# Retimed slot schedule of the macaron kernel: early norms for the first tiles, shorter softmax chain, and new start and tail placement of the output projection and second FFN

A Trainium2 kernel in Tile, reviewed for correctness before it was run.

## The reference

~~~python
import numpy as np
import jax
import jax.numpy as jnp
def _softmax(x, axis=-1):
    return jax.nn.softmax(x, axis=axis)
def _gelu(x):
    return jax.nn.gelu(x, approximate=True)
def _silu(x):
    return jax.nn.silu(x)
def _sigmoid(x):
    return jax.nn.sigmoid(x)
def _layernorm(x, axis=-1, eps=1e-05):
    m = jnp.mean(x, axis=axis, keepdims=True)
    v = jnp.var(x, axis=axis, keepdims=True)
    return (x - m) / jnp.sqrt(v + eps)
def _scatter_add(tgt, idx, src, axis=0):
    return tgt.at[idx].add(src)
def _segment_sum(src, seg, n):
    return jax.ops.segment_sum(src, seg, n)
kernel_name = 'mk_macaron_d1_jaxref_r2_50e679'
def setup_inputs(seed: int=0):
    np.random.seed(seed)
    _w = jnp.asarray
    def _L0_attn_setup():
        import jax, jax.numpy as jnp
        import numpy as np
        DIM = 512
        HEADS = 16
        HEAD_DIM = DIM // HEADS
        K = 13
        NS = K // 2
        SCALE = HEAD_DIM ** (-0.5)
        key = jax.random.key(seed)
        ks = jax.random.split(key, 5)
        B, L = (2, 2048)
        x = jax.random.normal(ks[0], (B, L, DIM), jnp.float32)
        qkv_w = jax.random.normal(ks[1], (3 * DIM, DIM), jnp.float32) * 0.02
        qkv_b = jnp.zeros((3 * DIM,), jnp.float32)
        rpb = jax.random.normal(ks[2], (HEADS, 2 * K - 1), jnp.float32) * 0.02
        proj_w = jax.random.normal(ks[3], (DIM, DIM), jnp.float32) * 0.02
        proj_b = jnp.zeros((DIM,), jnp.float32)
        return dict(x=x, qkv_w=qkv_w, qkv_b=qkv_b, rpb=rpb, proj_w=proj_w, proj_b=proj_b)
    _L0_attn_in = _L0_attn_setup()
    def _L0_ffn_setup():
        import jax, jax.numpy as jnp
        import numpy as np
        BLOCK_SIZE = 32
        FP6_E2M3_MAX = 7.5
        def _build_fp6_e2m3_grid():
            vals = set()
            for bits in range(64):
                s = bits >> 5 & 1
                e = bits >> 3 & 3
                m = bits & 7
                v = m / 8.0 if e == 0 else (1.0 + m / 8.0) * 2.0 ** (e - 1)
                vals.add(-v if s else v)
            return np.array(sorted(vals), dtype=np.float32)
        _GRID = jnp.asarray(_build_fp6_e2m3_grid())
        def _nearest_on_grid(x, grid):
            idx = jnp.clip(jnp.searchsorted(grid, x), 0, grid.shape[0] - 1)
            idx_lo = jnp.maximum(idx - 1, 0)
            v_hi = grid[idx]
            v_lo = grid[idx_lo]
            return jnp.where(jnp.abs(x - v_lo) <= jnp.abs(x - v_hi), v_lo, v_hi)
        def _mx_quantize(t, eps=1e-30):
            rows, K = t.shape
            blocks = t.reshape(rows, K // BLOCK_SIZE, BLOCK_SIZE)
            scales = jnp.maximum(jnp.max(jnp.abs(blocks), axis=-1) / FP6_E2M3_MAX, eps)
            q = _nearest_on_grid(blocks / scales[..., None], _GRID)
            return (q, scales)
        key = jax.random.key(seed)
        k1, k2, k3 = jax.random.split(key, 3)
        x = jax.random.normal(k1, (8, 4096, 512), dtype=jnp.float32)
        weight = jax.random.normal(k2, (512, 512), dtype=jnp.float32) * 0.02
        bias = jax.random.normal(k3, (512,), dtype=jnp.float32) * 0.02
        return {'x': x, 'weight': weight, 'bias': bias}
    _L0_ffn_in = _L0_ffn_setup()
    _d = {'L0_attn_x': _L0_attn_in['x'], 'L0_attn_qkv_w': _L0_attn_in['qkv_w'], 'L0_attn_qkv_b': _L0_attn_in['qkv_b'], 'L0_attn_rpb': _L0_attn_in['rpb'], 'L0_attn_proj_w': _L0_attn_in['proj_w'], 'L0_attn_proj_b': _L0_attn_in['proj_b'], 'L0_ffn_weight': _L0_ffn_in['weight'], 'L0_ffn_bias': _L0_ffn_in['bias']}
    _x0 = _d['L0_attn_x']
    _d['L0_attn_x'] = jax.random.normal(jax.random.fold_in(jax.random.key(seed), 1), (4, 4096, 512), dtype=_x0.dtype)
    del _x0
    return _d
def reference(L0_attn_x, L0_attn_qkv_w, L0_attn_qkv_b, L0_attn_rpb, L0_attn_proj_w, L0_attn_proj_b, L0_ffn_weight, L0_ffn_bias):
    def _L0_attn_ref(x, qkv_w, qkv_b, rpb, proj_w, proj_b):
        import jax, jax.numpy as jnp
        import numpy as np
        DIM = 512
        HEADS = 16
        HEAD_DIM = DIM // HEADS
        K = 13
        NS = K // 2
        SCALE = HEAD_DIM ** (-0.5)
        B, L, C = x.shape
        qkv = (x @ qkv_w.T + qkv_b).reshape(B, L, 3, HEADS, HEAD_DIM).transpose(2, 0, 3, 1, 4)
        q, k, v = (qkv[0] * SCALE, qkv[1], qkv[2])
        i = jnp.arange(L)
        ni = jnp.clip(i - NS, 0, L - K)
        pi = NS + jnp.where(i < NS, NS - i, 0) + jnp.where(i + NS >= L, L - i - 1 - NS, 0)
        j = jnp.arange(K)
        nbr = ni[:, None] + j[None, :]
        bidx = pi[:, None] + j[None, :]
        kg = k[:, :, nbr, :]
        vg = v[:, :, nbr, :]
        attn = jnp.einsum('bhld,bhlkd->bhlk', q, kg) + rpb[:, bidx][None]
        attn = jax.nn.softmax(attn, axis=-1)
        out = jnp.einsum('bhlk,bhlkd->bhld', attn, vg)
        out = out.transpose(0, 2, 1, 3).reshape(B, L, C)
        return out @ proj_w.T + proj_b
    def _L0_ffn_ref(x, weight, bias):
        import jax, jax.numpy as jnp
        import numpy as np
        BLOCK_SIZE = 32
        FP6_E2M3_MAX = 7.5
        def _build_fp6_e2m3_grid():
            vals = set()
            for bits in range(64):
                s = bits >> 5 & 1
                e = bits >> 3 & 3
                m = bits & 7
                v = m / 8.0 if e == 0 else (1.0 + m / 8.0) * 2.0 ** (e - 1)
                vals.add(-v if s else v)
            return np.array(sorted(vals), dtype=np.float32)
        _GRID = jnp.asarray(_build_fp6_e2m3_grid())
        def _nearest_on_grid(x, grid):
            idx = jnp.clip(jnp.searchsorted(grid, x), 0, grid.shape[0] - 1)
            idx_lo = jnp.maximum(idx - 1, 0)
            v_hi = grid[idx]
            v_lo = grid[idx_lo]
            return jnp.where(jnp.abs(x - v_lo) <= jnp.abs(x - v_hi), v_lo, v_hi)
        def _mx_quantize(t, eps=1e-30):
            rows, K = t.shape
            blocks = t.reshape(rows, K // BLOCK_SIZE, BLOCK_SIZE)
            scales = jnp.maximum(jnp.max(jnp.abs(blocks), axis=-1) / FP6_E2M3_MAX, eps)
            q = _nearest_on_grid(blocks / scales[..., None], _GRID)
            return (q, scales)
        batch_shape = x.shape[:-1]
        in_features = x.shape[-1]
        x2 = x.astype(jnp.float32).reshape(-1, in_features)
        w2 = weight.astype(jnp.float32)
        xq, xs = _mx_quantize(x2)
        wq, ws = _mx_quantize(w2)
        xd = (xq * xs[..., None]).reshape(x2.shape)
        wd = (wq * ws[..., None]).reshape(w2.shape)
        out = xd @ wd.T + bias
        return out.reshape(*batch_shape, -1)
    x = L0_attn_x
    x = x + 0.5 * _L0_ffn_ref(_layernorm(x, axis=-1), L0_ffn_weight, L0_ffn_bias)
    x = x + _L0_attn_ref(_layernorm(x, axis=-1), L0_attn_qkv_w, L0_attn_qkv_b, L0_attn_rpb, L0_attn_proj_w, L0_attn_proj_b)
    x = x + 0.5 * _L0_ffn_ref(_layernorm(x, axis=-1), L0_ffn_weight, L0_ffn_bias)
    return x
_drawn_inputs = setup_inputs
def setup_inputs(seed=0):
    import zlib
    import numpy as np
    out = dict(_drawn_inputs(seed))
    spreads = {'L0_attn_qkv_b': (0.0, 0.1), 'L0_attn_proj_b': (0.0, 0.1)}
    factors = {'L0_attn_rpb': 48.072, 'L0_ffn_bias': 3.017}
    for name, (base, spread) in spreads.items():
        noise = np.random.default_rng([zlib.crc32(name.encode()), seed]).standard_normal(out[name].shape)
        drawn = base * np.exp(spread * noise) if base else spread * noise
        out[name] = jnp.asarray(drawn.astype(out[name].dtype))
    for name, factor in factors.items():
        out[name] = (out[name] * factor).astype(out[name].dtype)
    return out
~~~

## The kernel before

This version passed the check below.

~~~python
from contextlib import ExitStack
import concourse.bass as bass
import concourse.tile as tile
from concourse import mybir
from concourse.masks import make_identity
from concourse._compat import with_exitstack
F32 = mybir.dt.float32
F16 = mybir.dt.float16
BF16 = mybir.dt.bfloat16
I32 = mybir.dt.int32
F8 = mybir.dt.float8e4
AF = mybir.ActivationFunctionType
ALU = mybir.AluOpType
AX = mybir.AxisListType
PSUM = bass.MemoryType.PSUM
DRAM = bass.MemoryType.DRAM
P = 128
HEADS = 16
NK = 13
NS = NK // 2
QN = 30
KN = QN + NK - 1
QR = 32
KV = 3 * KN
GROUP = 4
GT = GROUP * P
MAXB = 18
PSB = 6
RING = 8 * P
QB = 32
Q_MAX = 7.5
Q_EPS = 1e-30
LN_EPS = 1e-5
F8_SCALE = 64.0
BELOW_ONE = 1.0 - 2.0 ** -24
MASKED = -1e38
XS = 4.0
PS = 1024.0
QO, KO, VO, PO, FO = 0, 512, 1024, 1536, 2048
@with_exitstack
def macaron_kernel(
    ctx: ExitStack,
    tc: tile.TileContext,
    x: bass.AP,
    qkv_w: bass.AP,
    qkv_b: bass.AP,
    rpb: bass.AP,
    proj_w: bass.AP,
    proj_b: bass.AP,
    ffn_w: bass.AP,
    ffn_b: bass.AP,
    out: bass.AP,
):
    nc = tc.nc
    n_batch, length, dim = x.shape
    xf = x.rearrange("b l c -> (b l) c")
    of = out.rearrange("b l c -> (b l) c")
    KC = dim // P
    D = dim // HEADS
    NB = dim // QB
    NREL = 2 * NK - 1
    NT = n_batch * length // P
    NG = length // GT
    QSCALE = D ** -0.5
    assert D == QB == 32 and KC == 4 and rpb.shape == (HEADS, NREL) and length % GT == 0
    const = ctx.enter_context(tc.tile_pool(name="const", bufs=1))
    dram = ctx.enter_context(tc.tile_pool(name="dram", bufs=2, space=DRAM))
    ps_m = ctx.enter_context(tc.tile_pool(name="ps_m", bufs=3, space=PSUM))
    ps_s = ctx.enter_context(tc.tile_pool(name="ps_s", bufs=1, space=PSUM))
    ps_v = ctx.enter_context(tc.tile_pool(name="ps_v", bufs=1, space=PSUM))
    xp = ctx.enter_context(tc.tile_pool(name="xp", bufs=20))
    yp = ctx.enter_context(tc.tile_pool(name="yp", bufs=1))
    sm = ctx.enter_context(tc.tile_pool(name="sm", bufs=2))
    q8p = ctx.enter_context(tc.tile_pool(name="q8p", bufs=1))
    hlp = ctx.enter_context(tc.tile_pool(name="hlp", bufs=1))
    xtp = ctx.enter_context(tc.tile_pool(name="xtp", bufs=3))
    x2p = ctx.enter_context(tc.tile_pool(name="x2p", bufs=2))
    vtp = ctx.enter_context(tc.tile_pool(name="vtp", bufs=2))
    ident = const.tile([P, P], F32, name="ident")
    make_identity(nc, ident)
    nudge = const.tile([P, 1], F32, name="nudge")
    nc.gpsimd.memset(nudge, -(2.0 ** -28) * (1 + 2.0 ** -10))
    least = const.tile([P, 2 * NB], F32, name="least")
    nc.vector.memset(least, F8_SCALE * XS * Q_EPS)
    p_scale = const.tile([P, MAXB], F32, name="p_scale")
    nc.vector.memset(p_scale, PS)
    minus_half = const.tile([P, 2], F32, name="minus_half")
    nc.gpsimd.memset(minus_half, -0.5)
    wt = const.tile([P, 2, KC, 5 * dim], F16, name="wt")
    half_ffn_b = const.tile([P, dim], F32, name="half_ffn_b")
    after_b = const.tile([P, dim], F32, name="after_b")
    qk_b = const.tile([P, 2, KC], F32, name="qk_b")
    coef = const.tile([P, 4], F32, name="coef")
    cf, cp, alpha = coef[:, 0:1], coef[:, 1:2], coef[:, 2:3]
    table = const.tile([P, 3, KC, KN], F32, name="table")
    halo = const.tile([P, KC, 2, 2, KN], F16, name="halo")
    def bc(t, n):
        return t.unsqueeze(2).to_broadcast([t.shape[0], t.shape[1], n])
    def blocks(t):
        return t.rearrange("p (n q) -> p n q", q=QB)
    def tie_to_lower(t):
        nc.vector.scalar_tensor_tensor(t, t, BELOW_ONE, t, ALU.mult, ALU.min)
        ti = t.bitcast(I32)
        nc.vector.tensor_scalar(ti, ti, 1, None, ALU.bitwise_or)
    def product(pm, lhs, rhs):
        n = 0
        for a, b in ((0, 1), (1, 0), (0, 0)):
            for c in range(KC):
                nc.tensor.matmul(
                    pm, lhs(a, c), rhs(b, c), start=(n == 0), stop=(n == 3 * KC - 1)
                )
                n += 1
    slots = {}
    def begin(slot, stage, rank=5):
        slots.setdefault(slot, []).append((rank, stage))
    def run_slot(slot):
        for _, stage in sorted(slots.pop(slot, ()), key=lambda e: e[0]):
            for n, rank in stage:
                begin(slot + n, stage, rank)
                break
    xs, ys = {}, {}
    def load(t):
        xs[t] = xp.tile([P, dim], F32, tag="x", name=f"x{t}")
        nc.sync.dma_start(out=xs[t], in_=xf[t * P : (t + 1) * P, :])
    def statistics(t, which, mv):
        st = sm.tile([P, 6], F32, tag=f"st{which}", name=f"st{which}_{t}")
        nc.vector.bn_stats(st, xs[t])
        nc.vector.bn_aggr(mv, st)
    def factors(t, which, mv, n=1):
        rs = sm.tile([P, n], F32, tag=f"rs{which}{n}", name=f"rs{which}_{t}")
        nc.gpsimd.tensor_scalar(
            rs, mv[:, :n, 1], XS ** -2, LN_EPS * XS ** -2, ALU.mult, ALU.add
        )
        nc.gpsimd.tensor_tensor(rs, rs, minus_half[:, :n], ALU.pow)
        nb = sm.tile([P, n], F32, tag=f"nb{which}{n}", name=f"nb{which}_{t}")
        if n == 1:
            nc.gpsimd.tensor_scalar(nb, mv[:, 0, 0:1], rs, -1.0, ALU.mult, ALU.mult)
        else:
            nc.gpsimd.tensor_tensor(nb, mv[:, :n, 0], rs, ALU.mult)
            nc.gpsimd.tensor_scalar(nb, nb, -1.0, None, ALU.mult)
        return rs, nb
    def high(y, hl):
        nc.scalar.copy(hl[:, :, 0, :], y)
    def low(y, hl, dst):
        nc.vector.tensor_tensor(hl[:, :, 1, :], y, hl[:, :, 0, :], ALU.subtract)
        nc.sync.dma_start_transpose(out=dst, in_=hl.rearrange("p u s k -> p (u s k)"))
    together = {}
    def enlist(slot, t, which):
        together.setdefault(slot, ([], []))[0].append((t, which))
    def moments(slot, t, which):
        tiles, mv = together[slot]
        if not mv:
            mv.append(sm.tile([P, 2, 2], F32, tag="mv", name=f"mv{slot}"))
        statistics(t, which, mv[0][:, tiles.index((t, which)), :])
    def quantised_norms(slot):
        tiles, mv = together.pop(slot)
        n = len(tiles)
        rs, nb = factors(slot, "q", mv[0], n)
        yield 1, 1
        y = yp.tile([P, 2, dim], F32, tag="yq", bufs=2, name=f"yq{slot}")[:, :n]
        for u, (t, _) in enumerate(tiles):
            nc.scalar.activation(
                y[:, u], xs[t], AF.Identity, bias=nb[:, u : u + 1], scale=rs[:, u : u + 1]
            )
        yield 1, 1
        yb = y.rearrange("p u (n q) -> p (u n) q", q=QB)
        sc = sm.tile([P, 2 * NB], F32, tag="sc", name=f"sc{slot}")[:, : n * NB]
        nc.vector.tensor_reduce(sc, yb, AX.X, ALU.max, apply_absolute_value=True)
        nc.vector.scalar_tensor_tensor(
            sc, sc, F8_SCALE / Q_MAX, least[:, : n * NB], ALU.mult, ALU.max
        )
        r = sm.tile([P, 2 * NB], F32, tag="r", name=f"r{slot}")[:, : n * NB]
        nc.vector.reciprocal(r, sc)
        yield 1, 1
        nc.gpsimd.tensor_tensor(yb, yb, bc(r, QB), ALU.mult)
        yield 1, 1
        q8 = q8p.tile([P, 2, dim], F8, tag="q8", name=f"q8_{slot}")[:, :n]
        nc.scalar.activation(q8, y, AF.Identity, bias=nudge, saturate=False)
        yield 1, 3
        nc.gpsimd.tensor_tensor(
            yb, q8.rearrange("p u (n q) -> p (u n) q", q=QB), bc(sc, QB), ALU.mult
        )
        yield 1, 3
        hl = hlp.tile([P, 2, 2, dim], F16, tag="hlq", name=f"hlq{slot}")[:, :n]
        high(y, hl)
        yield 1, 1
        xT = xtp.tile([P, 2, 2, KC, P], F16, tag="xT", name=f"xT{slot}")
        low(y, hl, xT[:, :n].rearrange("p u s c q -> p (u s c) q"))
        for u, (t, _) in enumerate(tiles):
            ys[t] = xT[:, u]
    def ffn(t, which):
        xT = ys.pop(t)
        pm = ps_m.tile([P, dim], F32, tag="mm", name=f"pm{which}_{t}")
        product(
            pm, lambda s, c: xT[:, s, c, :], lambda s, c: wt[:, s, c, FO : FO + dim]
        )
        yield 1, 8
        nc.vector.scalar_tensor_tensor(xs[t], pm, cf, xs[t], ALU.mult, ALU.add)
    def first_half(t):
        yield from ffn(t, "f1")
        mv = sm.tile([P, 1, 2], F32, tag="mvn2", name=f"mvn2_{t}")
        statistics(t, "n2", mv[:, 0, :])
        yield 2, 2
        rs, nb = factors(t, "n2", mv)
        yield 1, 2
        y = yp.tile([P, 1, dim], F32, tag="yn2", bufs=1, name=f"yn2_{t}")
        nc.scalar.activation(y[:, 0], xs[t], AF.Identity, bias=nb, scale=rs)
        hl = hlp.tile([P, 1, 2, dim], F16, tag="hln2", name=f"hln2_{t}")
        high(y, hl)
        yield 1, 2
        g, i = divmod(t, GROUP)
        if i == 0:
            x2[g] = x2p.tile([P, 2, KC, GROUP, P], F16, tag="x2", name=f"x2_{g}")
        low(y, hl, x2[g][:, :, :, i, :].rearrange("p s c q -> p (s c) q"))
    x2 = {}
    v_dram = {}
    def values(t):
        g, i = divmod(t, GROUP)
        b, in_batch = divmod(t * P, length)
        if in_batch == 0:
            v_dram[b] = dram.tile([2, length, dim], F16, tag="vd", name=f"vd{b}")
        xg = x2[g]
        pm = ps_m.tile([P, dim], F32, tag="mm", name=f"pmv_{t}")
        product(pm, lambda s, c: xg[:, s, c, i, :], lambda s, c: wt[:, s, c, VO : VO + dim])
        yield 1, 7
        vt = vtp.tile([P, 2, dim], F16, tag="vt", name=f"vt{t}")
        nc.scalar.copy(vt[:, 0, :], pm)
        nc.vector.tensor_tensor(vt[:, 1, :], pm, vt[:, 0, :], ALU.subtract)
        nc.sync.dma_start(
            out=v_dram[b][:, in_batch : in_batch + P, :].rearrange("s l c -> l s c"), in_=vt
        )
    n_blocks = -(-length // QN)
    def span(j):
        q0 = min(j * QN, length - QN)
        return q0, min(max(q0 - NS, 0), length - KN)
    def kind(j):
        return 1 if j == 0 else 2 if j == n_blocks - 1 else 0
    def late(j):
        return QR - QN if j == n_blocks - 1 else 0
    group_blocks = []
    done = 0
    for g in range(NG):
        first = done
        while done < n_blocks and span(done)[1] + KN <= (g + 1) * GT:
            done += 1
        assert done - first <= MAXB
        group_blocks.append((first, done))
    assert done == n_blocks
    n_items = n_batch * NG * KC
    qk, probs, stacks = {}, {}, {}
    def item_of(m):
        g, c = divmod(m, KC)
        return g // NG, g % NG, c
    def project_qk(m):
        b, g, c = item_of(m)
        xg = x2[b * NG + g]
        t = qkp.tile([P, 2, 2, KN + GT], F16, tag="qk", name=f"qk{m}")
        qk[m] = t
        pms = []
        def project(s):
            pm = ps_m.tile([P, GT], F32, tag="mm", name=f"pmqk{s}_{m}")
            pms.append(pm)
            o = (QO, KO)[s] + c * P
            product(
                pm,
                lambda a, kc: wt[:, a, kc, o : o + P],
                lambda a, kc: xg[:, a, kc].rearrange("p i q -> p (i q)"),
            )
        def put_high(s):
            bias = qk_b[:, s, c : c + 1]
            nc.scalar.activation(t[:, s, 0, KN:], pms[s], AF.Identity, bias=bias)
        def put_low(s):
            bias = qk_b[:, s, c : c + 1]
            nc.vector.scalar_tensor_tensor(
                t[:, s, 1, KN:], pms[s], bias, t[:, s, 0, KN:], ALU.add, ALU.subtract
            )
        project(0)
        yield 1, 5
        project(1)
        put_high(0)
        if g > 0:
            nc.scalar.copy(t[:, :, :, :KN], halo[:, c])
        yield 1, 6
        put_low(0)
        put_high(1)
        if c == KC - 1:
            del x2[b * NG + g]
        yield 1, 0
        put_low(1)
        yield 2, 8
        if g + 1 < NG:
            nc.scalar.copy(halo[:, c], t[:, :, :, GT:])
    def load_stack(b, g, pair):
        j0, j1 = group_blocks[g]
        st = vsp.tile([P, MAXB, 2 * P], F16, tag="vs", name=f"vs{b}_{g}_{pair}")
        stacks[b, g, pair] = st
        vd = v_dram[b]
        runs = []
        for j in range(j0, j1):
            k0 = span(j)[1]
            if runs and k0 == runs[-1][1] + runs[-1][2] * QN:
                runs[-1][2] += 1
            else:
                runs.append([j - j0, k0, 1])
        for r, s in enumerate((0, 0, 1)):
            for i, k0, n in runs:
                nc.sync.dma_start(
                    out=st[r * KN : (r + 1) * KN, i : i + n, :],
                    in_=bass.AP(
                        vd.tensor, vd.offset + (s * length + k0) * dim + pair * 2 * P,
                        [[dim, KN], [QN * dim, n], [1, 2 * P]],
                    ),
                )
    def softmax(m):
        b, g, c = item_of(m)
        j0, j1 = group_blocks[g]
        n = j1 - j0
        t = qk.pop(m)
        ps = ps_s.tile([P, 3, 2, 256], F32, tag="s", name=f"ps{m}")
        for i in range(n):
            q0, k0 = (KN + at - g * GT for at in span(j0 + i))
            q0 -= late(j0 + i)
            u, w = divmod(i, PSB)
            for part, sides in ((0, 2), (1, 1)):
                for h in range(4):
                    rows = slice(h * D, (h + 1) * D)
                    nc.tensor.matmul(
                        ps[rows, u, :sides, w * KN : (w + 1) * KN],
                        t[rows, 0, part, q0 : q0 + QR], t[rows, 1, :sides, k0 : k0 + KN],
                        start=part == 0, stop=part == 1,
                    )
        def pieces(i, e):
            while i < e:
                u, w = divmod(i, PSB)
                whole = max((e - i) // PSB, 1) if w == 0 else 1
                f = min(e, (u + whole) * PSB)
                yield slice(u, u + whole), slice(w, w + (f - i) // whole)
                i = f
        yield 1, 9
        sf = sfp.tile([P, MAXB, KN], F32, tag="sf", name=f"sf{m}")
        s4 = sf.rearrange("p (u w) k -> p u w k", w=PSB)
        p4 = ps[:, :, :, : PSB * KN].rearrange("p u a (w k) -> p a u w k", k=KN)
        first = 1 if kind(j0) == 1 else 0
        last = n - (1 if kind(j1 - 1) == 2 else 0)
        for i, e in ((0, first), (first, last), (last, n)):
            for u, w in pieces(i, e):
                o = s4[:, u, w, :]
                bias = table[:, kind(j0 + i), c, :].unsqueeze(1).unsqueeze(1).to_broadcast(o.shape)
                nc.vector.tensor_tensor(o, p4[:, 0, u, w, :], bias, ALU.add)
        for u, w in pieces(0, n):
            o = s4[:, u, w, :]
            nc.vector.tensor_tensor(o, o, p4[:, 1, u, w, :], ALU.add)
        yield 5, 2
        s = sf[:, :n, :]
        top = sm.tile([P, MAXB], F32, tag="top", name=f"top{m}")
        nc.vector.tensor_reduce(top[:, :n], s, AX.X, ALU.max)
        yield 1, 4
        nc.gpsimd.tensor_tensor(s, s, bc(top[:, :n], KN), ALU.subtract)
        yield 1, 9
        nc.scalar.activation(s, s, AF.Exp, scale=alpha)
        yield 1, 4
        total = sm.tile([P, MAXB], F32, tag="total", name=f"total{m}")
        nc.vector.tensor_reduce(total[:, :n], s, AX.X, ALU.add)
        nc.vector.reciprocal(total[:, :n], total[:, :n])
        nc.vector.tensor_tensor(total[:, :n], total[:, :n], p_scale[:, :n], ALU.mult)
        yield 1, 4
        nc.gpsimd.tensor_tensor(s, s, bc(total[:, :n], KN), ALU.mult)
        yield 2, 8
        p = p_tile
        ph = p[:, :n, :KN]
        nc.scalar.copy(ph, s)
        nc.scalar.copy(p[:, :n, 2 * KN : KV], ph)
        yield 1, 4
        nc.gpsimd.tensor_tensor(p[:, :n, KN : 2 * KN], s, ph, ALU.subtract)
        pT = ptp.tile([P, MAXB, P], F16, tag="pT", name=f"pT{m}")
        nc.sync.dma_start_transpose(out=pT[:, :n, :], in_=p[:, :n, :].rearrange("p n k -> p (n k)"))
        probs[m] = pT
    def attend(m):
        b, g, c = item_of(m)
        j0, j1 = group_blocks[g]
        n = j1 - j0
        pT = probs.pop(m)
        st = stacks[b, g, c // 2]
        col = (c % 2) * P
        per = n if n * QN <= 512 else -(-n // 2)
        pv = ps_v.tile([P, 2, 512], F32, tag="v", name=f"pv{m}")
        for i in range(n):
            u, w = divmod(i, per)
            r = late(j0 + i)
            for h in range(4):
                nc.tensor.matmul(
                    pv[h * D : (h + 1) * D, u, w * QN : (w + 1) * QN],
                    st[:KV, i, col + h * D : col + (h + 1) * D],
                    pT[:KV, i, h * QR + r : h * QR + r + QN],
                    start=True, stop=True,
                )
        runs = []
        for i in range(n):
            u, w = divmod(i, per)
            q0 = b * length + (j0 + i) * QN
            skip = b * length + span(j0 + i)[0]
            skip = q0 - skip
            at, q, e = w * QN + skip, q0, QN - skip
            while e:
                k = min(e, (q // RING + 1) * RING - q)
                r = runs[-1] if runs else None
                if r and r[0] == u and r[1] + r[3] == at and q % RING:
                    r[3] += k
                else:
                    runs.append([u, at, q, k])
                at, q, e = at + k, q + k, e - k
        if c % 2 == 1:
            del stacks[b, g, c // 2]
        yield 1, 0
        for u, at, q, k in runs:
            r = q % RING
            nc.scalar.activation(
                ring[:, 0, c, r : r + k], pv[:, u, at : at + k], AF.Copy, scale=1.0 / PS
            )
        yield 1, 0
        for u, at, q, k in runs:
            r = q % RING
            nc.vector.scalar_tensor_tensor(
                ring[:, 1, c, r : r + k], pv[:, u, at : at + k], 1.0 / PS, ring[:, 0, c, r : r + k],
                ALU.mult, ALU.subtract,
            )
    def project_out(t, slot):
        r = t * P % RING
        pm = ps_m.tile([P, dim], F32, tag="mm", name=f"pmo_{t}")
        product(
            pm, lambda s, c: ring[:, s, c, r : r + P], lambda s, c: wt[:, s, c, PO : PO + dim]
        )
        yield 1, 8
        nc.vector.scalar_tensor_tensor(xs[t], pm, cp, xs[t], ALU.mult, ALU.add)
        moments(slot, t, "n3")
    def second_half(t):
        yield from ffn(t, "f2")
        nc.sync.dma_start(out=of[t * P : (t + 1) * P, :], in_=xs.pop(t))
    STEP = 7
    F1, V, QK, SC, PV, OUT, F2 = 6, 2 * STEP + 1, 5 * STEP + 3, 6 * STEP, 8 * STEP + 3, 13 * STEP + 2, 12
    def add_bias(t, b):
        nc.gpsimd.tensor_tensor(xs[t], xs[t], b, ALU.add)
    def one(f, *args):
        f(*args)
        return
        yield
    free = (n_items - 1) * STEP + PV + 3
    for t in range(NT):
        k = t * STEP
        begin(k - 18, one(load, t), 0)
        enlist(k - 10, t, "n1")
        begin(k - 11, one(moments, k - 10, t, "n1"), 1)
        begin(k + F1, first_half(t))
        begin(k + V, values(t))
        begin(k + F1 - 1, one(add_bias, t, half_ffn_b), 8)
        at = k + OUT
        if at > free:
            at = free + 4 * ((at - free) // STEP)
        begin(at - 5, one(add_bias, t, after_b), 8)
        enlist(at + 2, t, "n3")
        begin(at, project_out(t, at + 2))
        begin(at + F2 - 6, one(add_bias, t, half_ffn_b), 8)
        begin(at + F2, second_half(t))
    for slot in together:
        begin(slot, quantised_norms(slot), 1)
    for m in range(n_items):
        k = m * STEP
        begin(k + QK, project_qk(m))
        begin(k + SC, softmax(m), 6)
        begin(k + PV, attend(m), 6)
    for n in range(n_batch * NG):
        k = n * GROUP * STEP
        b, g = divmod(n, NG)
        begin(k + 6 * STEP, one(load_stack, b, g, 0), 9)
        begin(k + 8 * STEP, one(load_stack, b, g, 1), 9)
    with tc.tile_pool(name="setup", bufs=1) as sp, tc.tile_pool(name="scratch", bufs=2) as scr:
        fw = sp.tile([P, KC, dim], F32, name="fw")
        b12 = sp.tile([3 * KC, P], F32, name="b12")
        rp = sp.tile([HEADS, NREL + 2 * (QR - 1)], F32, name="rp")
        for o in range(KC):
            nc.sync.dma_start(out=fw[:, o, :], in_=ffn_w[o * P : (o + 1) * P, :])
        nc.scalar.dma_start(out=half_ffn_b, in_=ffn_b.partition_broadcast(P))
        nc.scalar.dma_start(out=after_b, in_=proj_b.partition_broadcast(P))
        nc.scalar.dma_start(out=b12, in_=qkv_b.rearrange("(c p) -> c p", p=P))
        nc.gpsimd.memset(rp, 0.0)
        nc.scalar.dma_start(out=rp[:, QR - 1 : QR - 1 + NREL], in_=rpb)
        rows = {}
        sq = sp.tile([P, 5 * KC], F32, name="sq")
        first = min(slots)
        for slot in range(first, first + 2 * STEP, STEP):
            run_slot(slot)
        chunks = (8, 9, 10, 11, 0, 4, 1, 5, 2, 6, 3, 7, 12, 13, 14, 15)
        for o in chunks:
            w, i = (qkv_w, o) if o < 3 * KC else (proj_w, o - 3 * KC)
            rows[o] = xp.tile([P, dim], F32, tag="x", name=f"rows{o}")
            nc.sync.dma_start(out=rows[o], in_=w[i * P : (i + 1) * P, :])
        for o in (*range(4 * KC, 5 * KC), *chunks):
            src = fw[:, o - 4 * KC, :] if o >= 4 * KC else rows[o]
            junk = scr.tile([P, dim], BF16, tag="junk", name=f"junk{o}")
            nc.scalar.activation(junk, src, AF.Square, accum_out=sq[:, o : o + 1])
        ptb = ps_m.tile([P, 512], F32, tag="mm", name="ptb")
        nc.tensor.transpose(ptb[:, : 3 * KC], b12, ident[: 3 * KC, : 3 * KC])
        bT = sp.tile([P, 3 * KC], F32, name="bT")
        nc.vector.tensor_copy(bT, ptb[:, : 3 * KC])
        b2 = sp.tile([P, 3 * KC], F32, name="b2")
        nc.vector.scalar_tensor_tensor(b2, bT, 2.0 ** -8, bT, ALU.mult, ALU.mult)
        nc.vector.tensor_tensor(sq[:, : 3 * KC], sq[:, : 3 * KC], b2, ALU.add)
        top5 = sp.tile([P, 5], F32, name="top5")
        up = sp.tile([P, 5], F32, name="up")
        down = sp.tile([P, 5], F32, name="down")
        def powers(lo, hi):
            w = hi - lo
            nc.vector.tensor_reduce(
                top5[:, lo:hi], sq[:, lo * KC : hi * KC].rearrange("p (m c) -> p m c", c=KC),
                AX.X, ALU.max,
            )
            ptn = ps_m.tile([P, 512], F32, tag="mm", name=f"ptn{lo}")
            nc.tensor.transpose(ptn[:w, :P], top5[:, lo:hi], ident)
            most = sp.tile([w, 1], F32, name=f"most{lo}")
            nc.vector.tensor_reduce(most, ptn[:w, :P], AX.X, ALU.max)
            diag = sp.tile([w, w], F32, name=f"diag{lo}")
            nc.vector.tensor_scalar(diag, ident[:w, :w], most, 2.0, ALU.mult, ALU.mult)
            ones_w = sp.tile([w, P], F32, name=f"ones{lo}")
            nc.gpsimd.memset(ones_w, 1.0)
            pb = ps_m.tile([P, 512], F32, tag="mm", name=f"pb{lo}")
            nc.tensor.matmul(pb[:, :w], ones_w, diag, start=True, stop=True)
            e = sp.tile([P, w], I32, name=f"e{lo}")
            nc.vector.tensor_copy(e.bitcast(F32), pb[:, :w])
            nc.vector.tensor_scalar(e, e, 23, None, ALU.logical_shift_right)
            nc.vector.tensor_scalar(e, e, 131, None, ALU.add)
            nc.vector.tensor_scalar(e, e, 1, None, ALU.logical_shift_right)
            nc.vector.tensor_scalar(e, e, 97, None, ALU.max)
            u, d = up[:, lo:hi].bitcast(I32), down[:, lo:hi].bitcast(I32)
            nc.vector.tensor_scalar(u, e, -1, 264, ALU.mult, ALU.add)
            nc.vector.tensor_scalar(u, u, 23, None, ALU.logical_shift_left)
            nc.vector.tensor_scalar(d, e, -10, None, ALU.add)
            nc.vector.tensor_scalar(d, d, 23, None, ALU.logical_shift_left)
        powers(4, 5)
        nc.vector.tensor_scalar(cf, down[:, 4:5], 0.5 / XS, None, ALU.mult)
        nc.gpsimd.tensor_scalar(half_ffn_b, half_ffn_b, 0.5, None, ALU.mult)
        def put_weights(o, hl):
            return nc.sync.dma_start_transpose(
                out=wt.rearrange("p s c o -> p (s c) o")[:, :, o * P : (o + 1) * P],
                in_=hl.rearrange("p s k -> p (s k)"),
            )
        def small(name):
            return sp.tile([P, KC * NB], F32, name=name)
        w_abs, w_sc, w_hi, w_lo, w_r = (
            small(s) for s in ("w_abs", "w_sc", "w_hi", "w_lo", "w_r")
        )
        def split_scale():
            nc.vector.tensor_scalar(
                w_hi.bitcast(I32), w_sc.bitcast(I32), -4096, None, ALU.bitwise_and
            )
            nc.vector.tensor_tensor(w_lo, w_sc, w_hi, ALU.subtract)
        for o in range(KC):
            nc.vector.tensor_reduce(
                w_abs[:, o * NB : (o + 1) * NB], blocks(fw[:, o, :]), AX.X, ALU.max,
                apply_absolute_value=True,
            )
        nc.vector.tensor_scalar(w_sc, w_abs, 1.0 / Q_MAX, None, ALU.mult)
        split_scale()
        nc.vector.scalar_tensor_tensor(w_abs, w_hi, -Q_MAX, w_abs, ALU.mult, ALU.add)
        nc.vector.scalar_tensor_tensor(w_abs, w_lo, -Q_MAX, w_abs, ALU.mult, ALU.add)
        nc.vector.scalar_tensor_tensor(w_sc, w_abs, 1.0 / Q_MAX, w_sc, ALU.mult, ALU.add)
        nc.vector.tensor_scalar(w_sc, w_sc, Q_EPS, None, ALU.max)
        nc.vector.reciprocal(w_r, w_sc)
        split_scale()
        w_back = small("w_back")
        nc.vector.tensor_scalar(w_back, w_sc, up[:, 4:5], F8_SCALE, ALU.mult, ALU.mult)
        def large(name, o, dt=F32):
            return scr.tile(
                [P, NB, QB], dt, tag=name, bufs=3 if name == "wu_" else KC, name=f"{name}{o}"
            )
        for o in range(KC):
            fwb = blocks(fw[:, o, :])
            def per(t):
                return bc(t[:, o * NB : (o + 1) * NB], QB)
            qh, q0 = large("wqh_", o, F16), large("wq0_", o)
            nc.vector.tensor_tensor(qh, fwb, per(w_r), ALU.mult)
            for i, b in enumerate((w_hi, w_lo)):
                u = large("wu_", f"{o}_{i}")
                nc.gpsimd.tensor_tensor(u, qh, per(b), ALU.mult)
                nc.vector.tensor_tensor(fwb, fwb, u, ALU.subtract)
            nc.vector.tensor_tensor(q0, fwb, per(w_r), ALU.mult)
            nc.vector.tensor_tensor(q0, q0, qh, ALU.add)
            q0f = q0.rearrange("p n q -> p (n q)")
            tie_to_lower(q0f)
            w8 = large("w8_", o, F8)
            nc.scalar.activation(
                w8.rearrange("p n q -> p (n q)"), q0f, AF.Copy, scale=1.0 / F8_SCALE,
                saturate=False,
            )
            nc.gpsimd.tensor_tensor(fwb, w8, per(w_back), ALU.mult)
            hl = scr.tile([P, 2, dim], F16, tag="whl", bufs=4, name=f"whlf{o}")
            nc.scalar.copy(hl[:, 0, :], fw[:, o, :])
            nc.vector.tensor_tensor(hl[:, 1, :], fw[:, o, :], hl[:, 0, :], ALU.subtract)
            put_weights(4 * KC + o, hl)
        ctx.enter_context(tc.manual_schedule())
        def put_scaled(o):
            s = up[:, o // KC : o // KC + 1]
            hl = scr.tile([P, 2, dim], F16, tag="whl", bufs=4, name=f"whl{o}")
            nc.scalar.activation(hl[:, 0, :], rows[o], AF.Copy, scale=s)
            yield 1, 9
            nc.vector.scalar_tensor_tensor(
                hl[:, 1, :], rows[o], s, hl[:, 0, :], ALU.mult, ALU.subtract
            )
            put_weights(o, hl)
        su, sd = up, down
        tab = sp.tile([P, 1], F32, name="tab")
        vb = sp.tile([P, KC], F32, name="vb")
        def scales():
            powers(0, 4)
            nc.vector.tensor_scalar(cp, sd[:, 2:3], sd[:, 3:4], 1.0 / XS, ALU.mult, ALU.mult)
            nc.vector.tensor_scalar(
                alpha, sd[:, 0:1], sd[:, 1:2], QSCALE * XS ** -2, ALU.mult, ALU.mult
            )
            nc.vector.tensor_scalar(
                tab, su[:, 0:1], su[:, 1:2], XS ** 2 / QSCALE, ALU.mult, ALU.mult
            )
            for s in (0, 1):
                nc.vector.tensor_scalar(
                    qk_b[:, s, :], bT[:, s * KC : (s + 1) * KC], su[:, s : s + 1], XS,
                    ALU.mult, ALU.mult,
                )
            nc.vector.tensor_scalar(
                vb, bT[:, 2 * KC :], su[:, 2:3], XS, ALU.mult, ALU.mult
            )
        def attention_bias():
            vbx = sp.tile([P, 2, KC, P], F16, name="vbx")
            nc.scalar.copy(vbx[:, 0], bc(vb, P))
            nc.vector.tensor_tensor(vbx[:, 1], bc(vb, P), vbx[:, 0], ALU.subtract)
            yield 1, 9
            pmb = ps_m.tile([P, dim], F32, tag="mm", name="pmb")
            product(pmb, lambda s, c: vbx[:, s, c, :], lambda s, c: wt[:, s, c, PO : PO + dim])
            yield 1, 9
            nc.vector.scalar_tensor_tensor(after_b, pmb, cp, after_b, ALU.mult, ALU.add)
        W = NREL + 2 * (QR - 1)
        rd = dram.tile([HEADS, QR, W], F32, tag="rd", name="rd")
        nc.sync.dma_start(out=rd, in_=rp.unsqueeze(1).to_broadcast([HEADS, QR, W]))
        shifted = sp.tile([P, KC, KN + NK - 1], F32, name="shifted")
        for h in range(4):
            nc.sync.dma_start(
                out=shifted[h * QR : (h + 1) * QR],
                in_=bass.AP(
                    rd.tensor, rd.offset + h * QR * W + QR - 1,
                    [[W - 1, QR], [4 * QR * W, KC], [1, KN + NK - 1]],
                ),
            )
        mask = sp.tile([QR, 3, KN], F32, name="mask")
        nc.gpsimd.memset(mask, 0.0)
        def keep(k, lo, hi, base, key, query):
            nc.gpsimd.affine_select(
                mask[:, k, lo:hi], mask[:, k, lo:hi], pattern=[[key, hi - lo]],
                compare_op=ALU.is_ge, fill=MASKED, base=base + key * lo, channel_multiplier=query,
            )
        keep(0, 0, KN, 0, 1, -1)
        keep(0, 0, KN, NK - 1, -1, 1)
        keep(1, 0, KN, NS, 1, -1)
        keep(1, NK, KN, NS, -1, 1)
        skip = QR - QN
        keep(2, 0, KN, NK - 1 + NS - skip, -1, 1)
        keep(2, 0, KN - NK, -NS + skip, 1, -1)
        masks = sp.tile([P, 3, KN], F32, name="masks")
        for h in range(4):
            nc.sync.dma_start(out=masks[h * QR : (h + 1) * QR], in_=mask)
        def put_table():
            for k, at in enumerate((NS, NK - 1, skip)):
                nc.vector.scalar_tensor_tensor(
                    table[:, k], shifted[:, :, at : at + KN], tab[:P],
                    masks[:, k : k + 1, :].to_broadcast([P, KC, KN]), ALU.mult, ALU.add,
                )
        begin(-11, one(scales), 9)
        for i, o in enumerate(chunks):
            begin(-9 + 2 * i, put_scaled(o), 9)
        begin(28, attention_bias(), 9)
        begin(26, one(put_table), 9)
        slot = first
        while slot < QK:
            run_slot(slot)
            slot += 1
    att = ctx.enter_context(tc.tile_pool(name="att", bufs=1))
    qkp = ctx.enter_context(tc.tile_pool(name="qkp", bufs=2))
    sfp = ctx.enter_context(tc.tile_pool(name="sfp", bufs=2))
    ptp = ctx.enter_context(tc.tile_pool(name="ptp", bufs=2))
    vsp = ctx.enter_context(tc.tile_pool(name="vsp", bufs=2))
    ring = att.tile([P, 2, KC, RING], F16, name="ring")
    p_tile = att.tile([P, MAXB, P], F16, name="p")
    nc.gpsimd.memset(p_tile, 0.0)
    while slots:
        run_slot(slot)
        slot += 1
_INS = [
    "L0_attn_x", "L0_attn_qkv_w", "L0_attn_qkv_b", "L0_attn_rpb", "L0_attn_proj_w",
    "L0_attn_proj_b", "L0_ffn_weight", "L0_ffn_bias",
]
def kernel(**inputs):
    import numpy as _np
    import concourse.bacc as _bacc
    from concourse.bass_utils import run_bass_kernel_spmd as _run
    nc = _bacc.Bacc("TRN2", target_bir_lowering=False, num_devices=1)
    arrays, args = {}, []
    for name in _INS:
        a = _np.ascontiguousarray(inputs[name])
        arrays[f"in_{name}_dram"] = a
        args.append(
            nc.dram_tensor(
                f"in_{name}_dram", a.shape, mybir.dt.from_np(a.dtype), kind="ExternalInput"
            ).ap()
        )
    shape = inputs["L0_attn_x"].shape
    args.append(nc.dram_tensor("out_dram", shape, F32, kind="ExternalOutput").ap())
    with tile.TileContext(nc, schedule_with_timeline_sim=True) as tc:
        macaron_kernel(tc, *args)
    r = _run(nc, [arrays], core_ids=[0])
    return r.results[0]["out_dram"]
~~~

## The change

The change retunes the hand-written slot schedule without altering the arithmetic. The norms of the first two tiles are issued before the manual schedule begins. The stages of `first_half`, `values`, `softmax` and the first `load_stack` move to slots where their engines are freer. At the end, `out_slot` and `second_slot` start the output projections of the last two groups as soon as their attention results are ready, and use the second FFN products to fill the tensor engine while the last norms run.

~~~diff
--- before.py
+++ after.py
@@ -197,18 +197,19 @@
         yield 1, 8
         nc.vector.scalar_tensor_tensor(xs[t], pm, cf, xs[t], ALU.mult, ALU.add)
     def first_half(t):
         yield from ffn(t, "f1")
+        yield 1, 2
         mv = sm.tile([P, 1, 2], F32, tag="mvn2", name=f"mvn2_{t}")
         statistics(t, "n2", mv[:, 0, :])
-        yield 2, 2
+        yield 1, 2
         rs, nb = factors(t, "n2", mv)
         yield 1, 2
         y = yp.tile([P, 1, dim], F32, tag="yn2", bufs=1, name=f"yn2_{t}")
         nc.scalar.activation(y[:, 0], xs[t], AF.Identity, bias=nb, scale=rs)
         hl = hlp.tile([P, 1, 2, dim], F16, tag="hln2", name=f"hln2_{t}")
         high(y, hl)
-        yield 1, 2
+        yield 2, 2
         g, i = divmod(t, GROUP)
         if i == 0:
             x2[g] = x2p.tile([P, 2, KC, GROUP, P], F16, tag="x2", name=f"x2_{g}")
         low(y, hl, x2[g][:, :, :, i, :].rearrange("p s c q -> p (s c) q"))
@@ -349,9 +350,9 @@
                 nc.vector.tensor_tensor(o, p4[:, 0, u, w, :], bias, ALU.add)
         for u, w in pieces(0, n):
             o = s4[:, u, w, :]
             nc.vector.tensor_tensor(o, o, p4[:, 1, u, w, :], ALU.add)
-        yield 5, 2
+        yield 1, 2
         s = sf[:, :n, :]
         top = sm.tile([P, MAXB], F32, tag="top", name=f"top{m}")
         nc.vector.tensor_reduce(top[:, :n], s, AX.X, ALU.max)
         yield 1, 4
@@ -369,9 +370,9 @@
         p = p_tile
         ph = p[:, :n, :KN]
         nc.scalar.copy(ph, s)
         nc.scalar.copy(p[:, :n, 2 * KN : KV], ph)
-        yield 1, 4
+        yield 2, 4
         nc.gpsimd.tensor_tensor(p[:, :n, KN : 2 * KN], s, ph, ALU.subtract)
         pT = ptp.tile([P, MAXB, P], F16, tag="pT", name=f"pT{m}")
         nc.sync.dma_start_transpose(out=pT[:, :n, :], in_=p[:, :n, :].rearrange("p n k -> p (n k)"))
         probs[m] = pT
@@ -435,44 +436,60 @@
         moments(slot, t, "n3")
     def second_half(t):
         yield from ffn(t, "f2")
         nc.sync.dma_start(out=of[t * P : (t + 1) * P, :], in_=xs.pop(t))
+    EARLY = 2
     STEP = 7
-    F1, V, QK, SC, PV, OUT, F2 = 6, 2 * STEP + 1, 5 * STEP + 3, 6 * STEP, 8 * STEP + 3, 13 * STEP + 2, 12
-    def add_bias(t, b):
-        nc.gpsimd.tensor_tensor(xs[t], xs[t], b, ALU.add)
+    F1, V, QK, SC, PV, OUT, F2 = 5, 2 * STEP + 6, 5 * STEP + 3, 6 * STEP, 8 * STEP + 3, 13 * STEP + 2, 12
+    def add_bias(t, b, idle=True):
+        engine = nc.gpsimd if idle else nc.vector
+        engine.tensor_tensor(xs[t], xs[t], b, ALU.add)
     def one(f, *args):
         f(*args)
         return
         yield
-    free = (n_items - 1) * STEP + PV + 3
+    def out_slot(t):
+        g, i = divmod(t, GROUP)
+        ready = (g * GROUP + KC - 1) * STEP + PV + 3
+        if g == NT // GROUP - 1:
+            return ready + i
+        if g == NT // GROUP - 2:
+            return ready + 4 + 4 * i
+        return t * STEP + OUT
+    def second_slot(t):
+        left = NT - t
+        if left <= GROUP:
+            return out_slot(t) + 12
+        if left <= GROUP + 2:
+            return out_slot(NT - 1) + 3 + GROUP - left
+        return out_slot(t) + (F2 + 2 if left <= 2 * GROUP else F2)
     for t in range(NT):
         k = t * STEP
         begin(k - 18, one(load, t), 0)
         enlist(k - 10, t, "n1")
-        begin(k - 11, one(moments, k - 10, t, "n1"), 1)
+        if not 0 < t < EARLY:
+            begin(k - 11, one(moments, k - 10, t, "n1"), 1)
         begin(k + F1, first_half(t))
         begin(k + V, values(t))
-        begin(k + F1 - 1, one(add_bias, t, half_ffn_b), 8)
-        at = k + OUT
-        if at > free:
-            at = free + 4 * ((at - free) // STEP)
+        begin(k + F1, one(add_bias, t, half_ffn_b), 8)
+        at = out_slot(t)
         begin(at - 5, one(add_bias, t, after_b), 8)
         enlist(at + 2, t, "n3")
         begin(at, project_out(t, at + 2))
-        begin(at + F2 - 6, one(add_bias, t, half_ffn_b), 8)
-        begin(at + F2, second_half(t))
+        begin(at + 6, one(add_bias, t, half_ffn_b, NT - t > GROUP), 8)
+        begin(second_slot(t), second_half(t))
     for slot in together:
-        begin(slot, quantised_norms(slot), 1)
+        if slot >= EARLY * STEP - 10:
+            begin(slot, quantised_norms(slot), 1)
     for m in range(n_items):
         k = m * STEP
         begin(k + QK, project_qk(m))
         begin(k + SC, softmax(m), 6)
         begin(k + PV, attend(m), 6)
     for n in range(n_batch * NG):
         k = n * GROUP * STEP
         b, g = divmod(n, NG)
-        begin(k + 6 * STEP, one(load_stack, b, g, 0), 9)
+        begin(k + 6 * STEP + 4, one(load_stack, b, g, 0), 9)
         begin(k + 8 * STEP, one(load_stack, b, g, 1), 9)
     with tc.tile_pool(name="setup", bufs=1) as sp, tc.tile_pool(name="scratch", bufs=2) as scr:
         fw = sp.tile([P, KC, dim], F32, name="fw")
         b12 = sp.tile([3 * KC, P], F32, name="b12")
@@ -488,8 +505,13 @@
         sq = sp.tile([P, 5 * KC], F32, name="sq")
         first = min(slots)
         for slot in range(first, first + 2 * STEP, STEP):
             run_slot(slot)
+        for t in range(EARLY):
+            if t:
+                moments(t * STEP - 10, t, "n1")
+            for _ in quantised_norms(t * STEP - 10):
+                pass
         chunks = (8, 9, 10, 11, 0, 4, 1, 5, 2, 6, 3, 7, 12, 13, 14, 15)
         for o in chunks:
             w, i = (qkv_w, o) if o < 3 * KC else (proj_w, o - 3 * KC)
             rows[o] = xp.tile([P, dim], F32, tag="x", name=f"rows{o}")
~~~

## The check

The check is the build for the chip, then a run in the instruction-level simulator with its race detector on. The run must end, and the outputs must be finite and agree with the reference within bounds. The ways it can end:

A. it passes
B. a data race: two accesses to the same memory (SBUF, PSUM or DRAM) that nothing orders, a PSUM bank conflict among them
C. a semaphore race: a wait that different increments can meet, or an increment or clear that is not ordered with a wait and can change what the wait sees
D. deadlock or hang: instructions wait on each other for ever, whether the build finds the cycle, the simulator stops, or the run times out
E. NaN or inf turns up in an output or on the way
F. wrong values: finite, but they differ from the reference by more than the check allows
G. a read of memory that was never written or still holds another tile's data, or an access out of bounds
H. the build refuses the kernel: no space, an operand or instruction that the hardware rules do not allow, or a check of the builder such as low-precision accumulation
I. the chip stops the program with an error

## The review, before the run

Under `manual_schedule`, Tile orders accesses by the order in which the code issues them. A consumer placed in a slot before its producer therefore reads old data with no race reported, if the tile it reads was already written. Each moved stage has to be checked against its producer's slot.

**Head.** `first` is -18, and slots -18 and -11 load tiles 0 and 1 and take tile 0's moments. The `EARLY` loop takes tile 1's moments and drains both generators. The guards `0 < t < EARLY` and `slot >= 4` prevent a second run. Two `xT` tiles stay live of three. Safe.

**first_half.** The product is at 7t+5, the update at +6, statistics at +7, and the x2 write still at +11. `values` at 7t+20 reads after that. Safe.

**V to stack.** The last V store of group n is at 28n+42, and `load_stack` pair 0 moved to 28n+46. Safe.

**softmax.** The pT transpose is now at 7m+52 and `attend` at 7m+59. pT lives seven slots with two buffers. `p_tile` is rewritten at 7m+57, after the 7m+52 transpose. Safe.

**PSUM.** `ps_m` peaks at three live tiles: mod-7 slot 5 (qk0, qk1, f1), slot 927 (out119, out120, qk0) and slot 928 (out120, qk0, qk1). Three buffers suffice. Bank totals are unchanged at eight.

**mv tiles.** The tail norm slots are 928, 929, 933, 937, 941 and 953 to 956. Each holds one tile, so `[P, 2, 2]` is enough.

**Transposes.** All still issue from sync, so there is one transposing stream.

**Tail buffers (doubtful).** `yq` has two buffers and each y lives from s+1 to s+7.
- Norms 928 and 929 hold both buffers when 933 wants one at slot 934. Its rank-1 activation precedes 928's rank-3 `high` on the scalar engine.
- Norms 953 to 956 want four y tiles at once, and 955's y at slot 956 precedes 953's q8 at slot 957.
- If `manual_schedule` fixes scalar order strictly, this is a slot deadlock at build. If ready work may pass a blocked first write, it is only a stall.
- The code shown does not settle which. The old tail spacing of 4 never tested it.

**Ring, output projection (least trust).** `project_out(t)` reads `ring[:, s, c, r : r + P]` for all four c. `out_slot` takes a group's attention to be complete at that group's own `ready`.

That does not hold for the fourth tile of a group that is not the last of its batch. `group_blocks` admits a block only when its key span ends inside the group. For in-batch group 6 the test is 30j+36 <= 3584, so the last block is j=118 and its queries end at 3569. Queries 3570 to 3583 belong to block 119, which group 7 computes. They are the last 14 rows of tile 27 of the batch, which is t=123 in batch 3.

The normal `t * STEP + OUT` respects this. Tile 4g+3 runs at 28g+114, and the next group's ring writes finish at 28g+110. The old tail put tile 123 at slot 951.

The new branch `return ready + 4 + 4 * i` gives 923+4+12 = 939 for t=123. The group-31 attends run at 927, 934, 941 and 948, each writing the ring in the following two slots. At 939 only c=0 and c=1 have been written.

For c=2 and c=3, ring columns 498 to 511 still hold results from 1024 queries earlier. The ring is one tile, already written, so the read is legal, finite and ordered. The later write simply waits for it.

Heads 8 to 15 are therefore wrong in 14 rows, before the output projection and the second FFN. Attention outputs near 0.2 through 0.02 weights give errors around 0.1. That is far above the error of the hi/lo fp16 products, though it touches only 14 of 16384 rows.

Tiles 120 to 122 need only group 30, and their slots 927, 931 and 935 follow 923. Tiles 124 to 127 start at 951, after the last ring write at 950. Both are safe.

A 9%, B 1%, C 1%, D 25%, E 1%, F 60%, G 1%, H 2%, I 0%

Forecast: F

## The result

The version deadlocked.

~~~text
DeadlockException: Deadlock detected!
Tile yq933_48197 (needed by I-48198, InstActivation from kernel.py::162) is waiting for a slot of tag 'yq' of pool 'yp' (bufs=2); all of that tag's slots are held by yq928_47973, yq929_47982.
If the tiles on a line above must be live at the same time, raise bufs= for their tag or give some of them another tag.
  line 735, in kernel: with tile.TileContext(nc, schedule_with_timeline_sim=True) as tc:
~~~

## The repair

A later version passed the same check. Against the failing version:

~~~diff
--- before.py
+++ after.py
@@ -150,26 +150,30 @@
     def moments(slot, t, which):
         tiles, mv = together[slot]
         if not mv:
-            mv.append(sm.tile([P, 2, 2], F32, tag="mv", name=f"mv{slot}"))
+            mv.append(sm.tile([P, 2, 2], F32, tag="mv", bufs=4, name=f"mv{slot}"))
         statistics(t, which, mv[0][:, tiles.index((t, which)), :])
     def quantised_norms(slot):
         tiles, mv = together.pop(slot)
         n = len(tiles)
         rs, nb = factors(slot, "q", mv[0], n)
         yield 1, 1
-        y = yp.tile([P, 2, dim], F32, tag="yq", bufs=2, name=f"yq{slot}")[:, :n]
+        spare = tiles[0][0] >= NT - GROUP
+        if spare:
+            y = xp.tile([P, dim], F32, tag="x", name=f"yq{slot}").unsqueeze(1)
+        else:
+            y = yp.tile([P, 2, dim], F32, tag="yq", bufs=2, name=f"yq{slot}")[:, :n]
         for u, (t, _) in enumerate(tiles):
             nc.scalar.activation(
                 y[:, u], xs[t], AF.Identity, bias=nb[:, u : u + 1], scale=rs[:, u : u + 1]
             )
         yield 1, 1
         yb = y.rearrange("p u (n q) -> p (u n) q", q=QB)
-        sc = sm.tile([P, 2 * NB], F32, tag="sc", name=f"sc{slot}")[:, : n * NB]
+        sc = sm.tile([P, 2 * NB], F32, tag="sc", bufs=4, name=f"sc{slot}")[:, : n * NB]
         nc.vector.tensor_reduce(sc, yb, AX.X, ALU.max, apply_absolute_value=True)
         nc.vector.scalar_tensor_tensor(
             sc, sc, F8_SCALE / Q_MAX, least[:, : n * NB], ALU.mult, ALU.max
         )
-        r = sm.tile([P, 2 * NB], F32, tag="r", name=f"r{slot}")[:, : n * NB]
+        r = sm.tile([P, 2 * NB], F32, tag="r", bufs=4, name=f"r{slot}")[:, : n * NB]
         nc.vector.reciprocal(r, sc)
         yield 1, 1
         nc.gpsimd.tensor_tensor(yb, yb, bc(r, QB), ALU.mult)
@@ -181,7 +185,11 @@
             yb, q8.rearrange("p u (n q) -> p (u n) q", q=QB), bc(sc, QB), ALU.mult
         )
         yield 1, 3
-        hl = hlp.tile([P, 2, 2, dim], F16, tag="hlq", name=f"hlq{slot}")[:, :n]
+        if spare:
+            hl = xp.tile([P, dim], F32, tag="x", name=f"hlq{slot}").bitcast(F16)
+            hl = hl.rearrange("p (u s k) -> p u s k", u=1, s=2)
+        else:
+            hl = hlp.tile([P, 2, 2, dim], F16, tag="hlq", name=f"hlq{slot}")[:, :n]
         high(y, hl)
         yield 1, 1
         xT = xtp.tile([P, 2, 2, KC, P], F16, tag="xT", name=f"xT{slot}")
@@ -453,7 +461,7 @@
         if g == NT // GROUP - 1:
             return ready + i
         if g == NT // GROUP - 2:
-            return ready + 4 + 4 * i
+            return ready + 6 + 4 * i
         return t * STEP + OUT
     def second_slot(t):
         left = NT - t
@@ -475,7 +483,7 @@
         begin(at - 5, one(add_bias, t, after_b), 8)
         enlist(at + 2, t, "n3")
         begin(at, project_out(t, at + 2))
-        begin(at + 6, one(add_bias, t, half_ffn_b, NT - t > GROUP), 8)
+        begin(at + 6, one(add_bias, t, half_ffn_b, NT - t > GROUP or t % 2), 8)
         begin(second_slot(t), second_half(t))
     for slot in together:
         if slot >= EARLY * STEP - 10:
~~~

## Which parts matter

Each of these was run through the same check:

- the repair without its part at lines 153 to 153 (from `mv.append(sm.tile([P, 2, 2], F32, tag="mv", name=f"mv{slot}"))`) of the failing version: passed the check
- the repair without its part at lines 172 to 172 (from `r = sm.tile([P, 2 * NB], F32, tag="r", name=f"r{slot}")[:, : n * NB]`) of the failing version: passed the check
- the repair without its part at lines 184 to 184 (from `hl = hlp.tile([P, 2, 2, dim], F16, tag="hlq", name=f"hlq{slot}")[:, :n`) of the failing version: passed the check
- the repair without its part at lines 167 to 167 (from `sc = sm.tile([P, 2 * NB], F32, tag="sc", name=f"sc{slot}")[:, : n * NB`) of the failing version: deadlocked ("DeadlockException: Deadlock detected! / Tile sc955_48746 (needed by I-48747, InstTensorReduce from kernel.py::172) is waiting for a slot of tag 'sc' of pool 'sm' (bufs=2); all of that tag's slots are held by sc953_48693, sc954_48723. / Tile q8_954_48763 (needed by I-48764, InstActivation from kernel.py::182) is waiting for a slot of tag 'q8' of pool 'q8p' (bufs=1); all of that tag's slots are held by q8_953_48752.")
- only the part of the repair at lines 153 to 153 (from `mv.append(sm.tile([P, 2, 2], F32, tag="mv", name=f"mv{slot}"))`) of the failing version: deadlocked, as before
- only the part of the repair at lines 160 to 160 (from `y = yp.tile([P, 2, dim], F32, tag="yq", bufs=2, name=f"yq{slot}")[:, :`) of the failing version: deadlocked, as before

## Why

**Lines at fault.** The new `out_slot` returns `ready + 4 + 4 * i` for the second-to-last group and `ready + i` for the last. Norm generators then start closer together than the two buffers of tag `yq` allow.

**Lifetime of one y.** A `quantised_norms(s)` generator first writes y at slot s+1, with the Identity activation. It writes q8 at s+4, runs `high` on the scalar engine at s+6 with rank 3, and runs `low`, the last reader, at s+7. With two buffers, the third of three norms is first written in a later slot than the first one's last reader only if it starts at least 7 slots after the first.

**The three norms.**
- Tile 119 keeps `t * STEP + OUT` = 926, so its norm is 928.
- Tile 120 has ready = 28·30+83 = 923 and runs at 927, so its norm is 929.
- Tile 121 runs at 931, so its norm is 933.

The distance from 928 to 933 is 5.

**The cycle.** In code order the waiter comes first: yq933's activation, slot 934, rank 1. The holder's remaining work comes later: yq928's `high` in slot 934 at rank 3, and its `low` in slot 935. yq929's readers run until 936. The activation waits for yq928's slot. That slot waits for `high`, and `high` stands behind the activation on the scalar engine. That nothing may overtake under `manual_schedule` is inferred from the outcome; both printed deadlocks fit it. The old tail spaced its norms 4 apart, so the third came 8 slots after the first.

**Repair, first clash.** `ready + 6 + 4 * i` moves the norms to 931, 935, 939 and 943. yq935 is first written at 936, after yq928's `low` at 935. This is a real cure by arithmetic. It was not run alone, nor was the repair run without it. The `spare` y at line 160 cannot help here, because it covers only tiles 124 and up. The run with that part alone deadlocked as before.

**Repair, tail.** Norms 953 to 956 start one slot apart, and two further shortages lie behind the printed one.
- y: yq955's activation at 956 precedes q8 of 953 at 957. Moving these y tiles into the 20 `x` buffers removes that (the repair without it was not run).
- `sc`: it lives from s+2 to s+5. The repair without `bufs=4` deadlocked. sc955's reduce at 957 waits for sc953, whose last reader is the GpSimd multiply at 958, rank 3. That multiply stands behind norm 955's multiply by `r` at 958, rank 1, which needs sc955. The q8_954 wait in that message follows from the same stuck multiply.

**Not needed.** Leaving out the `mv`, `r` or `hl` part still passed, each singly. mv is used within two neighbouring slots and r from s+2 to s+3. hlq954 at 960, rank 3, follows 953's `low` at 960, rank 1. Dropping all three together was not run. The `t % 2` engine choice in `add_bias` takes no slot of these tags; it was not run apart.

**Smallest repair supported for the deadlocks (not run; the early ring read for tile 123 is a separate question):** the `ready + 6` spacing, the spare y, and `bufs=4` on `sc`.

## On a chip

No program reaches the chip, since the build stops. The same order with the same two buffers would hang there too: the Trainium skill ("TensorE: Matmul & The Clock Gate") calls the ScalarE queue strict FIFO, so the activation would wait for a release that cannot come before a later scalar instruction has run.

## The review in hindsight

The review named the cause exactly: "Norms 928 and 929 hold both buffers when 933 wants one at slot 934. Its rank-1 activation precedes 928's rank-3 `high` on the scalar engine." It then chose F, with D at 25%.

What went wrong is the weight given to "If ready work may pass a blocked first write, it is only a stall." and to "The code shown does not settle which." `ctx.enter_context(tc.manual_schedule())` and the whole hand-ranked slot table point to fixed engine order, and the review had itself begun from issue order. A build deadlock also comes before any value is compared, so D should have outranked F.

The F argument leaned on "far above the error of the hi/lo fp16 products", but the check's bounds were not known. The repaired version runs tile 123 at 941, still before the c=2 and c=3 ring writes at 942 and later, and it passed. By the same arithmetic the early read remains. Whether the bounds admit its 14 rows or the arithmetic is off is not settled.

The tail y shortage was seen; the `sc` shortage behind it was not.

## What to carry to other kernels

When stages are moved in a hand-ordered schedule, list for each tag the slot of first write and of last read, and check that the tile `bufs` places later is first written after the earlier one's last reader. Within one slot, compare ranks: where engine order is fixed and no other slot of the tag can come free, a waiter, or work that depends on it, that stands ahead of the holder's reader on that reader's engine is a deadlock, not a stall. Do this for every tag in the generator, because clearing one shortage can uncover the next, as `sc` did here. Check the seam between the regular spacing and the special tail as well as the tail itself.
